# A change to a kernel

A Trainium2 kernel in Tile for eight cores. Each change is traced through the code before it is run; then its result is given, and at the end why.

## The inputs

From the reference program:

~~~python
kernel_name = 'mk_pixart_resid_d1_seqx_r2_48d257'
~~~

The reference program's inputs, by name, type and shape, before any split over the cores:

~~~text
x: bfloat16 [8, 512, 512]
ctx_1024: bfloat16 [8, 512, 512]
cond_1024: bfloat16 [8, 512]
L0_xcond_fusion_W: bfloat16 [512, 1024]
L0_xcond_fusion_b: bfloat16 [512]
L0_xcond_ln_gamma: bfloat16 [512]
L0_xcond_ln_beta: bfloat16 [512]
L0_ffn_W_fc: bfloat16 [2048, 512]
L0_ffn_ln_w: bfloat16 [2048]
L0_ffn_ln_b: bfloat16 [2048]
L0_ffn_W_proj: bfloat16 [512, 2048]
~~~

## The kernel

This version passes the check below. Lines that stand in the diff are not repeated here, as marked.

~~~python
import concourse.bass as bass
import concourse.tile as tile
from concourse import mybir
from concourse.masks import make_identity
AF = mybir.ActivationFunctionType
# ... lines 6 to 11 stand in the diff
        "x": (MESH, None, None),
        "L0_xcond_fusion_W": (MESH, None),
        "L0_xcond_fusion_b": (MESH,),
        "L0_ffn_W_fc": (MESH, None),
        "L0_ffn_W_proj": (None, MESH),
        "L0_ffn_ln_w": (MESH,),
        "L0_ffn_ln_b": (MESH,),
    }
def kernel(tc, ins, outs):
    nc = tc.nc
    out = outs[0]
    x, ctx, cond = ins["x"], ins["ctx_1024"], ins["cond_1024"]
    gam, bet = ins["L0_xcond_ln_gamma"], ins["L0_xcond_ln_beta"]
    GROUPS = [list(range(8))]
    pid = nc.sync.partition_id()
    with tc.sbuf_pool(name="cst", bufs=1) as cst, \
            tc.sbuf_pool(name="sm", bufs=4) as sm, \
            tc.psum_pool(name="pu", bufs=1) as pu:
        wk_cm = tc.sbuf_pool(name="wka", bufs=2)
        wk = wk_cm.__enter__()
        def ps_bf(tag="prep", bufs=1):
            return pu.tile([128, 1024], BF, name=tag, bufs=bufs)
        def ps_f(tag="prep", bufs=1):
            return pu.tile([128, 512], F32, name=tag, bufs=bufs)
        def ps_u(d):
            return ps_f("u%d" % d, 2)
        x_sb = cst.tile([128, 4, 512], BF, name="x_sb")
        xv = x[0].rearrange("(t p) d -> p t d", p=128)
        nc.scalar.dma_start(out=x_sb[:, 0:2, :], in_=xv[:, 0:2, :])
        nc.sync.dma_start(out=x_sb[:, 2:4, :], in_=xv[:, 2:4, :])
        ctx0 = wk.tile([128, 4, 512], BF, name="big0", bufs=1)
        nc.scalar.dma_start(out=ctx0[:], in_=ctx[0].rearrange("(t p) i -> p t i", p=128))
        lA = pid // 4 + 1
        rowu = (pid % 4) * 128
        wall = cst.tile([128, 2, 512], BF, name="wall")
        gcol = cst.tile([128, 4], BF, name="gcol")
        bcol_ = cst.tile([128, 4], BF, name="bcol")
        c0row = cst.tile([128, 512], BF, name="c0row")
        gb2 = cst.tile([128, 512], BF, name="gb2")
        nc.gpsimd.memset(c0row[:], 0.0)
        nc.gpsimd.memset(gb2[:], 0.0)
        cbc = cst.tile([128, 3], BF, name="cbc")
        wfu = cst.tile([64, 2, 512], BF, name="wfu")
        fc_mine = cst.tile([128, 2, 512], BF, name="fc_mine")
        pr_mine = cst.tile([128, 4, 256], BF, name="pr_mine")
        lnw = cst.tile([128, 2], BF, name="lnw")
        lnb = cst.tile([128, 2], BF, name="lnb")
        def ld(o, i):
# ... lines 60 to 74 stand in the diff
        ld(lnb[:], ins["L0_ffn_ln_b"].rearrange("(t p) -> p t", p=128))
        ident = cst.tile([128, 128], BF, name="ident")
        make_identity(nc, ident[:])
        identf = cst.tile([128, 128], F32, name="identf")
        ones = cst.tile([128, 512], BF, name="ones")
        nc.vector.memset(ones[:], 1.0)
        warm = sm.tile([128, 1], BF, name="warm", bufs=1)
        nc.scalar.activation(warm[:], ones[:, 0:1], AF.Sigmoid)
# ... lines 83 to 92 stand in the diff
        nc.vector.memset(inv2048[:], 1.0 / 2048)
        onesf = cst.tile([128, 128], F32, name="onesf")
        nc.gpsimd.memset(onesf[:], 1.0)
        mhalf = cst.tile([128, 8], F32, name="mhalf")
        nc.gpsimd.memset(mhalf[:], -0.5)
        dg = cst.tile([128, 4, 128], BF, name="dg")
        gf = cst.tile([128, 4], F32, name="gf")
        cT_m = cst.tile([128, 2, 4, 128], BF, name="cT_m")
        fu_m = cst.tile([128, 2, 4, 64], BF, name="fu_m")
        cTA = cst.tile([128, 8, 4, 128], BF, name="cTA")
        cTB = cst.tile([128, 8, 4, 128], BF, name="cTB")
        fusT = cst.tile([128, 8, 2, 4, 64], BF, name="fusT")
        brow_m = cst.tile([2, 320], BF, name="brow_m")
        brow = cst.tile([128, 8, 320], BF, name="brow")
        nc.gpsimd.memset(brow[:], 0.0)
        nbt = {}
        for i in range(8):
            nbt[i] = cst.tile([128, 256], BF, name="nbt%d" % i)
        fcT_m = cst.tile([128, 4, 256], BF, name="fcT_m")
        fcT = cst.tile([128, 8, 4, 256], BF, name="fcT")
        prT_m = cst.tile([128, 2, 512], BF, name="prT_m")
        prT = cst.tile([128, 8, 2, 512], BF, name="prT")
        asum_m = cst.tile([128, 2], F32, name="asum_m")
        asum = cst.tile([128, 8, 2], F32, name="asum")
        cc_m = cst.tile([128, 4, 2], F32, name="cc_m")
        ccg = cst.tile([128, 8, 4, 2], F32, name="ccg")
        with tc.collective(replica_groups=GROUPS, sems=8,
                           shared_outs=[cTA[:], cTB[:], fusT[:], brow[0:2], fcT[:], prT[:], asum[:], ccg[:]]) as cc:
            S = cc.sems
            def gather(dst, src, pat, sem):
                cc.remote_dma_broadcast_einops(dst, src, remote_sem=sem, repeat=pat)
                cc.wait_inc(sem, 16, acquire=[dst])
            def rstd_of(var, n):
                ve = sm.tile([128, 4], F32, name="ve")
                nc.vector.tensor_scalar(ve[:, 0:n], var, 1e-5, None, ALU.add)
# ... lines 128 to 155 stand in the diff
                    for k in range(4):
                        nc.tensor.transpose(p[:, k * 128:(k + 1) * 128], wall[:, u, k * 128:(k + 1) * 128], ident[:])
                else:
                    for i in range(2):
# ... lines 160 to 191 stand in the diff
                    o = i * 256
                    for k in range(4):
                        rhs = wT[:, u, o + k * n:o + (k + 1) * n].rearrange("p (o f) -> p o f", o=1).to_broadcast([128, 4, n])
                        nc.tensor.matmul(q[:, o:o + 4 * n], ng[:, k:k + 1].to_broadcast([128, 128]), rhs, start=(k == 0), stop=False)
                    for k in range(4):
# ... lines 197 to 209 stand in the diff
                p = ps_f()
                for u in range(2):
                    nc.tensor.matmul(p[0:2, u * 128:(u + 1) * 128], cb[:, u, :], ident[:], start=True, stop=False)
                    for k in range(4):
                        nc.tensor.matmul(p[0:2, u * 128:(u + 1) * 128], bt2[:, k, :], wT[:, u, k * 128:(k + 1) * 128], start=False, stop=(k == 3))
                nc.tensor.matmul(p[0:2, 256:320], cb[0:64, 2, :], ident[0:64, 0:64], start=True, stop=False)
                for i in range(8):
# ... lines 217 to 301 stand in the diff
                if l == 3:
                    return cTB[:, h, k, :]
                return cTA[:, (l - 1) * 4 + h, k, :]
            def bcol(l, h):
# ... lines 306 to 440 stand in the diff
            nc.scalar.activation(xn2[:], x2[:, t, :], AF.Identity, bias=nmr[:], scale=rs[:, 0:1])
            p = ps_bf("res%d" % (t % 2))
# ... lines 443 to 463 stand in the diff
                gg = g[:, s, hg * 4:hg * 4 + 4, :]
                for ip in range(2):
                    u = pu.tile([128, 2, 256], F32, name="u%d" % ip, bufs=2)
                    for i in range(2):
                        h = hg * 4 + ip * 2 + i
# ... lines 469 to 474 stand in the diff
                    sq = wk.tile([128, 4, 256], BF, name="sqg")
# ... lines 476 to 490 stand in the diff
                    st = ps_f()
                    for b in range(2):
                        for q, acc in enumerate((accg, accq)):
                            for k in range(4):
                                nc.tensor.matmul(st[:, q * 2 + b:q * 2 + b + 1], acc[:, k, b * 128:(b + 1) * 128], inv2048[:], start=(k == 0), stop=(k == 3))
                    nm = sm.tile([128, 2], F32, name="nm")
                    nc.vector.tensor_scalar(nm[:], st[:, 0:2], -1.0, None, ALU.mult)
                    m2 = sm.tile([128, 2], F32, name="m2b")
                    nc.vector.tensor_tensor(m2[:], nm[:], nm[:], ALU.mult)
                    ve = sm.tile([128, 2], F32, name="veb")
                    nc.vector.scalar_tensor_tensor(ve[:], st[:, 2:4], 1e-5, m2[:], ALU.add, ALU.subtract)
                    rr = sm.tile([128, 2], F32, name="rrb")
                    nc.gpsimd.tensor_tensor(rr[:], ve[:], mhalf[:, 0:2], ALU.pow)
                o = ps_u(t % 2)
                for h in range(16):
                    nc.tensor.matmul(o[:], g[:, s, h, tb * 128:(tb + 1) * 128], prT[:, h // 2, h % 2, :], start=(h == 0), stop=(h == 15))
                t1 = wk.tile([128, 512], F32, name="t1")
                nc.vector.scalar_tensor_tensor(t1[:], c12[:, 0, :], nm[:, tb:tb + 1], o[:], ALU.mult, ALU.add)
                nc.vector.scalar_tensor_tensor(om[:, t, :], t1[:], rr[:, tb:tb + 1], x2c[:, t, :], ALU.mult, ALU.add)
                cc.remote_dma_broadcast_einops(og[:, :, t, :], om[:, t, :], remote_sem=S[t], repeat="R p f -> S p R f")
                cc.wait_inc(S[t], 16, acquire=[og[:, :, t, :]])
                eng = nc.sync if t % 2 == 0 else nc.scalar
                eng.dma_start(out=out[:, t * 128:(t + 1) * 128, :].rearrange("b p d -> p b d"), in_=og[:, :, t, :])
        wk_cm.__exit__(None, None, None)
~~~

## The check

Each version is built for the chip and then run in the instruction-level simulator with its race detector on. The run must end, and the outputs must be finite and agree with the reference within bounds. A version can fail by a data race, a semaphore race, a deadlock, NaN or inf, wrong values, a read of memory that it has not written, or a refusal by the build. The simulator fills memory that was never written with NaN and refuses most reads of bytes that still belong to an earlier tile. Tile gives a tile its slot at its first write; tiles of one tag take their slots in the order in which the code first writes them, while other ready work may be reordered; a deadlock over slots is found when the kernel is built. The race detector takes semaphore waits and drains, with what follows from them, as order. Queue order serves between TensorE's matmuls and transposes, except in the row-tile case below; on another engine it does not order a compute instruction's write after an earlier compute instruction's read, whatever the distance. It also counts as data races, when nothing orders them, two engines on one PSUM bank and 32-partition quadrant, reads included; two matmuls from different row tiles of one tiling mode into one bank and quadrant; and two Pool instructions in which different Q7 cores both read or both write the same 16 partitions, the cores being counted from each operand's start partition. A wait on an engine's compute instruction covers its earlier compute instructions. Most reads of SBUF or PSUM bytes last written under another tensor's name are refused, padding included.

## Change 1, to the kernel above

~~~diff
--- before.py
+++ after.py
@@ -6,6 +6,7 @@
 ALU = mybir.AluOpType
 BF = mybir.dt.bfloat16
 F32 = mybir.dt.float32
+ET = mybir.EngineType
 MESH = ("core_a", "core_b", "hbm")
 def input_shard_spec():
     return {
@@ -60,15 +61,15 @@
             nc.sync.dma_start(out=o, in_=i)
         ld(wall[:, 0, :], ctx[bass.ds(lA, 1), bass.ds(rowu, 128), :].rearrange("l p i -> p (l i)"))
         ld(gcol[:], gam.rearrange("(t p) -> p t", p=128))
-        ld(bcol_[:], bet.rearrange("(t p) -> p t", p=128))
         ld(c0row[0:1, :], cond[0:1, :])
+        ld(fc_mine[:], ins["L0_ffn_W_fc"].rearrange("(t p) d -> p t d", p=128))
+        ld(pr_mine[:], ins["L0_ffn_W_proj"].rearrange("(t p) h -> p t h", p=128))
         ld(wall[:, 1, :], ctx[3, bass.ds(rowu, 128), :])
         ld(wfu[:], ins["L0_xcond_fusion_W"].rearrange("p (l i) -> p l i", l=2))
+        ld(bcol_[:], bet.rearrange("(t p) -> p t", p=128))
         ld(cbc[:, 0:1], cond[bass.ds(lA, 1), bass.ds(rowu, 128)].rearrange("l p -> p l"))
         ld(cbc[:, 1:2], cond[3:4, bass.ds(rowu, 128)].rearrange("l p -> p l"))
         ld(cbc[0:64, 2:3], ins["L0_xcond_fusion_b"].rearrange("(p o) -> p o", o=1))
-        ld(fc_mine[:], ins["L0_ffn_W_fc"].rearrange("(t p) d -> p t d", p=128))
-        ld(pr_mine[:], ins["L0_ffn_W_proj"].rearrange("(t p) h -> p t h", p=128))
         ld(gb2[0:1, :], gam.rearrange("(o h) -> o h", o=1))
         ld(gb2[1:2, :], bet.rearrange("(o h) -> o h", o=1))
         ld(lnw[:], ins["L0_ffn_ln_w"].rearrange("(t p) -> p t", p=128))
@@ -83,10 +84,9 @@
         wp = ps_f("res1")
         for _ in range(6):
             nc.tensor.matmul(wp[:], ones[:, 0:128], ones[:], start=True, stop=True)
-        for t in range(4):
-            nc.tensor.matmul(wp[:], ones[:, 0:128], x_sb[:, t, :], start=True, stop=True)
-        for t in range(4):
-            nc.tensor.matmul(wp[:], ones[:, 0:128], ctx0[:, t, :], start=True, stop=True)
+        def keep_warm(n):
+            for _ in range(n):
+                nc.tensor.matmul(wp[:], ones[:, 0:128], ones[:], start=True, stop=True)
         inv512 = cst.tile([128, 1], BF, name="inv512")
         nc.vector.memset(inv512[:], 1.0 / 512)
         inv2048 = cst.tile([128, 1], BF, name="inv2048")
@@ -128,28 +128,44 @@
                 rs = sm.tile([128, 4], F32, name="rs")
                 nc.gpsimd.tensor_tensor(rs[:, 0:n], ve[:, 0:n], mhalf[:, 0:n], ALU.pow)
                 return rs
-            order = tc.manual_schedule(engines={mybir.EngineType.DVE, mybir.EngineType.Activation})
+            order = tc.manual_schedule(engines={ET.DVE, ET.Activation, ET.PE, ET.Pool})
             order.__enter__()
+            idh = cst.tile([128, 128], BF, name="idh")
+            cb = cst.tile([128, 3, 2], BF, name="cb")
+            bt2 = cst.tile([128, 4, 2], BF, name="bt2")
+            ng = cst.tile([128, 4], BF, name="ng")
+            wT = wk.tile([128, 3, 512], BF, name="wT", bufs=1)
+            W0 = cst.tile([128, 4, 512], BF, name="W0")
+            c12 = cst.tile([128, 2, 512], F32, name="c12")
+            xb = cst.tile([128, 4, 512], BF, name="xb")
+            wb = cst.tile([128, 2, 2], BF, name="wb")
+            lnwf = cst.tile([128, 2], F32, name="lnwf")
+            th = cst.tile([128, 2], F32, name="th")
+            nth = cst.tile([128, 2], F32, name="nth")
             st6 = sm.tile([128, 4, 6], F32, name="bst")
             mv = sm.tile([128, 4, 2], F32, name="mv")
             xn = wk.tile([128, 4, 512], BF, name="big1", bufs=1)
-            for t in range(4):
+            xT = {}
+            def bn(t):
                 nc.vector.bn_stats(st6[:, t, :], x_sb[:, t, :])
                 nc.vector.bn_aggr(mv[:, t, :], st6[:, t, :])
-                if t == 1:
-                    rs01 = rstd_of(mv[:, 0:2, 1], 2)
-            for t in range(2):
-                nc.vector.tensor_scalar(xn[:, t, :], x_sb[:, t, :], mv[:, t, 0:1], rs01[:, t:t + 1], ALU.subtract, ALU.mult)
-            rs23 = rstd_of(mv[:, 2:4, 1], 2)
-            W0 = cst.tile([128, 4, 512], BF, name="W0")
-            for kp in range(2):
+            def xnorm(t, rs):
+                nc.vector.tensor_scalar(xn[:, t, :], x_sb[:, t, :], mv[:, t, 0:1], rs[:, t % 2:t % 2 + 1], ALU.subtract, ALU.mult)
+            def w0_T(kp):
                 p = ps_bf(("prep", "res0")[kp])
                 for i in range(2):
                     for t in range(4):
                         nc.tensor.transpose(p[:, i * 512 + t * 128:i * 512 + (t + 1) * 128],
                                             ctx0[:, t, (kp * 2 + i) * 128:(kp * 2 + i + 1) * 128], ident[:])
-                nc.scalar.copy(W0[:, kp * 2:kp * 2 + 2, :], p[:])
-            wT = wk.tile([128, 3, 512], BF, name="wT", bufs=1)
+                return p
+            def xT_T(c):
+                xT[c] = cst.tile([128, 4, 256], BF, name="xT%d" % c)
+                p = ps_bf("u0", 2)
+                for k in range(4):
+                    for t in range(2):
+                        o = k * 256 + t * 128
+                        nc.tensor.transpose(p[:, o:o + 128], xn[:, 2 * c + t, k * 128:(k + 1) * 128], ident[:])
+                return p
             def row_T(u):
                 p = ps_bf("u1", 2)
                 if u < 2:
@@ -160,32 +176,44 @@
                         for k in range(4):
                             o = (i * 4 + k) * 64
                             nc.tensor.transpose(p[:, o:o + 64], wfu[:, i, k * 128:(k + 1) * 128], ident[0:64, 0:64])
-                nc.scalar.copy(wT[:, u, :], p[:, 0:512])
-            row_T(0)
-            row_T(1)
-            xT = {}
-            for c in range(2):
-                if c == 1:
-                    for t in range(2, 4):
-                        nc.vector.tensor_scalar(xn[:, t, :], x_sb[:, t, :], mv[:, t, 0:1], rs23[:, t - 2:t - 1], ALU.subtract, ALU.mult)
-                xT[c] = cst.tile([128, 4, 256], BF, name="xT%d" % c)
-                p = ps_bf("u0", 2)
-                for k in range(4):
-                    for t in range(2):
-                        o = k * 256 + t * 128
-                        nc.tensor.transpose(p[:, o:o + 128], xn[:, 2 * c + t, k * 128:(k + 1) * 128], ident[:])
-                nc.vector.tensor_copy(xT[c][:, 0:2, :], p[:, 0:512])
-                nc.scalar.copy(xT[c][:, 2:4, :], p[:, 512:1024])
-            row_T(2)
-            order.__exit__(None, None, None)
+                return p
+            bn(0)
+            bn(1)
+            rs01 = rstd_of(mv[:, 0:2, 1], 2)
+            bn(2)
+            xnorm(0, rs01)
+            xnorm(1, rs01)
+            bn(3)
+            rs23 = rstd_of(mv[:, 2:4, 1], 2)
+            pA, pB = w0_T(0), w0_T(1)
+            nc.scalar.copy(W0[:, 0:2, :], pA[:])
+            nc.vector.tensor_copy(W0[:, 2:4, :], pB[:])
+            p = xT_T(0)
+            nc.vector.tensor_copy(xT[0][:, 0:2, :], p[:, 0:512])
+            nc.scalar.copy(xT[0][:, 2:4, :], p[:, 512:1024])
+            keep_warm(2)
+            xnorm(2, rs23)
+            xnorm(3, rs23)
+            p = row_T(0)
+            nc.scalar.copy(wT[:, 0, :], p[:, 0:512])
+            p = xT_T(1)
+            nc.vector.tensor_copy(xT[1][:, 0:2, :], p[:, 0:512])
+            nc.scalar.copy(xT[1][:, 2:4, :], p[:, 512:1024])
+            for k, w in enumerate((fc_mine, pr_mine)):
+                junk = wk.tile([128, 1024], BF, name="qpos", bufs=1)
+                nc.scalar.activation(junk[:], w[:], AF.Abs, accum_out=asum_m[:, k:k + 1])
+            gather(asum[:], asum_m[:], "R p f -> S p R f", S[4])
+            nc.vector.tensor_copy(gf[:], gcol[:])
+            for h in range(4):
+                nc.vector.tensor_scalar(dg[:, h, :], ident[:], gf[:, h:h + 1], None, ALU.mult)
+            nc.vector.tensor_scalar(ng[:], gcol[:], -1.0 / 512, None, ALU.mult)
+            nc.vector.tensor_copy(identf[:], ident[:])
+            nc.vector.tensor_scalar(idh[:], ident[:], 0.5, None, ALU.mult)
             for i in range(8):
                 nc.gpsimd.memset(nbt[i][:], 0.0)
-            cb = cst.tile([128, 3, 2], BF, name="cb")
-            bt2 = cst.tile([128, 4, 2], BF, name="bt2")
             nc.gpsimd.memset(cb[:], 0.0)
             nc.gpsimd.memset(bt2[:], 0.0)
-            ng = cst.tile([128, 4], BF, name="ng")
-            def prep_unit(u, dst):
+            def unit(u, dst):
                 q = ps_f("u1", 2)
                 n, parts = (128, 1) if u < 2 else (64, 2)
                 for i in range(parts):
@@ -197,13 +225,7 @@
                         sl = slice(o + k * n, o + (k + 1) * n)
                         nc.tensor.matmul(q[:, sl], dg[:, k, :], wT[:, u, sl], start=False, stop=(k == 3))
                 nc.scalar.copy(dst, q[:])
-            def prep_ctx():
-                nc.vector.tensor_copy(gf[:], gcol[:])
-                for h in range(4):
-                    nc.vector.tensor_scalar(dg[:, h, :], ident[:], gf[:, h:h + 1], None, ALU.mult)
-                nc.vector.tensor_scalar(ng[:], gcol[:], -1.0 / 512, None, ALU.mult)
-                prep_unit(0, cT_m[:, 0, :, :])
-                gather(cTA[:], cT_m[:, 0, :, :], "R p k f -> S p R k f", S[0])
+            def bias_rows():
                 nc.vector.tensor_copy(cb[:, 0:2, 0], cbc[:, 0:2])
                 nc.vector.tensor_copy(cb[0:64, 2, 0:1], cbc[0:64, 2:3])
                 nc.vector.tensor_copy(bt2[:, :, 1], bcol_[:])
@@ -217,85 +239,75 @@
                     nc.tensor.matmul(p[0:2, 256:320], bt2[:, i % 4, :], wT[:, 2, i * 64:(i + 1) * 64], start=False, stop=(i == 7))
                 nc.vector.tensor_copy(brow_m[:], p[0:2, 0:320])
                 gather(brow[0:2, :, :], brow_m[:], "R p f -> S p R f", S[3])
-            def prep_ctx2():
-                prep_unit(1, cT_m[:, 1, :, :])
-                gather(cTB[:], cT_m[:, 1, :, :], "R p k f -> S p R k f", S[1])
-                prep_unit(2, fu_m[:])
-                gather(fusT[:], fu_m[:], "R p l k f -> S p R l k f", S[2])
-            def prep_asum():
-                for k, w in enumerate((fc_mine, pr_mine)):
-                    junk = wk.tile([128, 1024], BF, name="qpos", bufs=1)
-                    nc.scalar.activation(junk[:], w[:], AF.Abs, accum_out=asum_m[:, k:k + 1])
-                gather(asum[:], asum_m[:], "R p f -> S p R f", S[4])
-            c12 = cst.tile([128, 2, 512], F32, name="c12")
-            xb = cst.tile([128, 4, 512], BF, name="xb")
-            def prep_ffn():
-                nc.vector.tensor_copy(identf[:], ident[:])
-                idh = cst.tile([128, 128], BF, name="idh")
-                nc.vector.tensor_scalar(idh[:], ident[:], 0.5, None, ALU.mult)
+            def thresholds():
                 as2 = sm.tile([128, 2], F32, name="as2")
                 nc.vector.tensor_reduce(as2[:], asum[:].rearrange("p r f -> p f r"), mybir.AxisListType.X, ALU.add)
                 thp = ps_f()
                 nc.tensor.matmul(thp[:, 0:2], onesf[:], as2[:], start=True, stop=True)
-                th = cst.tile([128, 2], F32, name="th")
-                nth = cst.tile([128, 2], F32, name="nth")
                 nc.vector.tensor_scalar(th[:], thp[:, 0:2], 0.5 / (2048 * 512), 0.5e-6, ALU.mult, ALU.add)
                 nc.vector.tensor_scalar(th[:], th[:], 1.0 + 2.0 ** -22, None, ALU.mult)
                 nc.vector.tensor_scalar(nth[:], th[:], -1.0, None, ALU.mult)
-                sg = {}
-                for w, src in enumerate((fc_mine, pr_mine)):
-                    for i, b in enumerate((nth, th)):
-                        if i == 0:
-                            sgt = wk.tile([128, 2, 1024], BF, name="big%d" % w, bufs=1)
-                        sg[w, i] = sgt[:, i, :]
-                        nc.scalar.activation(sg[w, i], src[:].rearrange("p a b -> p (a b)"), AF.Sign, bias=b[:, w:w + 1])
-                def sgn_T(p, po, w, o):
-                    for i in range(2):
-                        nc.tensor.matmul(p[:, po:po + 128], sg[w, i][:, o:o + 128], idh[:], start=(i == 0), stop=(i == 1))
-                for kp in range(2):
-                    p = ps_f()
-                    for k in range(2):
-                        for t in range(2):
-                            sgn_T(p, k * 256 + t * 128, 0, t * 512 + (kp * 2 + k) * 128)
-                    nc.scalar.copy(fcT_m[:, kp * 2:kp * 2 + 2, :], p[:])
-                gather(fcT[:], fcT_m[:], "R p k f -> S p R k f", S[5])
-                prQ = wk.tile([128, 2, 512], BF, name="prQ", bufs=1)
-                wb = cst.tile([128, 2, 2], BF, name="wb")
+            sg = {}
+            def signs(w, i):
+                if i == 0:
+                    sg[w] = wk.tile([128, 2, 1024], BF, name="big%d" % w, bufs=1)
+                src = (fc_mine, pr_mine)[w]
+                nc.scalar.activation(sg[w][:, i, :], src[:].rearrange("p a b -> p (a b)"), AF.Sign, bias=(nth, th)[i][:, w:w + 1])
+            def sgn_T(p, po, w, o):
+                for i in range(2):
+                    nc.tensor.matmul(p[:, po:po + 128], sg[w][:, i, o:o + 128], idh[:], start=(i == 0), stop=(i == 1))
+            def fc_T(kp):
+                p = ps_f()
+                for k in range(2):
+                    for t in range(2):
+                        sgn_T(p, k * 256 + t * 128, 0, t * 512 + (kp * 2 + k) * 128)
+                nc.scalar.copy(fcT_m[:, kp * 2:kp * 2 + 2, :], p[:])
+                if kp == 1:
+                    gather(fcT[:], fcT_m[:], "R p k f -> S p R k f", S[5])
+            def ln_cols():
                 nc.vector.tensor_copy(wb[:, :, 0], lnw[:])
                 nc.vector.tensor_copy(wb[:, :, 1], lnb[:])
-                lnwf = cst.tile([128, 2], F32, name="lnwf")
                 nc.vector.tensor_copy(lnwf[:], lnw[:])
-                for j in range(2):
-                    p = ps_f()
-                    for t in range(4):
-                        sgn_T(p, t * 128, 1, t * 256 + j * 128)
-                    nc.scalar.copy(prQ[:, j, :], p[:])
-                    nc.scalar.mul(prT_m[:, j, :], p[:], lnwf[:, j:j + 1])
-                gather(prT[:], prT_m[:], "R p j f -> S p R j f", S[6])
+            prQd = {}
+            def pr_T(j):
+                p = ps_f()
+                if j == 0:
+                    prQd[0] = wk.tile([128, 2, 512], BF, name="qpos", bufs=1)
+                prQ = prQd[0]
+                for t in range(4):
+                    sgn_T(p, t * 128, 1, t * 256 + j * 128)
+                nc.scalar.copy(prQ[:, j, :], p[:])
+                nc.scalar.mul(prT_m[:, j, :], p[:], lnwf[:, j:j + 1])
+                if j == 1:
+                    gather(prT[:], prT_m[:], "R p j f -> S p R j f", S[6])
+            def cc_cols():
                 ccp = ps_f()
+                prQ = prQd[0]
                 for dt in range(4):
                     for j in range(2):
                         nc.tensor.matmul(ccp[:, dt * 2:dt * 2 + 2], prQ[:, j, dt * 128:(dt + 1) * 128], wb[:, j, :], start=(j == 0), stop=(j == 1))
                 nc.vector.tensor_copy(cc_m[:], ccp[:, 0:8])
                 gather(ccg[:], cc_m[:], "R p j f -> S p R j f", S[7])
-            def prep_late():
-                ccs = sm.tile([128, 8], F32, name="ccs")
-                nc.vector.tensor_reduce(ccs[:], ccg[:].rearrange("p r j f -> p (j f) r"), mybir.AxisListType.X, ALU.add)
-                for q in range(2):
-                    bc = ps_f()
-                    for dt in range(4):
-                        nc.tensor.matmul(bc[:, dt * 128:(dt + 1) * 128], ccs[:, dt * 2 + q:dt * 2 + q + 1].to_broadcast([128, 128]), identf[:], start=True, stop=True)
-                    nc.scalar.copy(c12[:, q, :], bc[:])
-                fb = ps_f()
-                nc.tensor.matmul(fb[:], ones[:, 0:128], brow[:, :, 256:320], start=True, stop=True)
-                for t in range(4):
-                    nc.vector.tensor_tensor(xb[:, t, :], fb[:], x_sb[:, t, :], ALU.add)
+            ccs = cst.tile([128, 8], F32, name="ccs")
+            def c_row(q):
+                if q == 0:
+                    nc.vector.tensor_reduce(ccs[:], ccg[:].rearrange("p r j f -> p (j f) r"), mybir.AxisListType.X, ALU.add)
+                bc = ps_f()
+                for dt in range(4):
+                    nc.tensor.matmul(bc[:, dt * 128:(dt + 1) * 128], ccs[:, dt * 2 + q:dt * 2 + q + 1].to_broadcast([128, 128]), identf[:], start=True, stop=True)
+                nc.scalar.copy(c12[:, q, :], bc[:])
+            fbt = {}
+            def x_bias(t):
+                if t == 0:
+                    fbt[0] = ps_f()
+                    nc.tensor.matmul(fbt[0][:], ones[:, 0:128], brow[:, :, 256:320], start=True, stop=True)
+                nc.vector.tensor_tensor(xb[:, t, :], fbt[0][:], x_sb[:, t, :], ALU.add)
             inp = {(d, c): xT[c] for d in range(2) for c in range(2)}
             nbp = {}
             rfin, rsfin = {}, {}
-            carry = {}
             for d in range(2):
                 rsfin[d] = cst.tile([128, 4], F32, name="rsf%d" % d)
+            stt = pu.tile([128, 2, 256], F32, name="st", bufs=1)
             def wcol(l, k, h):
                 if l == 0:
                     return W0[:, k, h * 128:(h + 1) * 128]
@@ -306,135 +318,232 @@
                 if l == 3:
                     return brow[:, h, 128:256]
                 return brow[:, (l - 1) * 4 + h, 0:128]
-            def gates(l, d, c):
-                res = []
-                t_in = inp[d, c]
-                for hp in range(2):
-                    u = ps_u(d)
-                    for i in range(2):
-                        h = hp * 2 + i
-                        us = u[:, i * 256:(i + 1) * 256]
-                        for k in range(4):
-                            nc.tensor.matmul(us, wcol(l, k, h), t_in[:, k, :], start=(k == 0), stop=False)
-                        brw = c0row[:, h * 128:(h + 1) * 128] if l == 0 else bcol(l, h)
-                        nc.tensor.matmul(us, brw, ones[:, 0:256], start=False, stop=True)
+            steps = {}
+            class Step:
+                def __init__(self, i):
+                    self.i = i
+                    self.l, self.ci, self.d = i // 4, (i % 4) // 2, i % 2
+                    self.c = self.ci if self.d == 0 else 1 - self.ci
+                    self.own_gates = i < 2 or i >= 4
+                    self.gt = {} if self.own_gates else steps[3 - i].gt
+                    self.u, self.sc, self.sq = {}, {}, {}
+                def g_pe(self, hp, i):
+                    l, d, c = self.l, self.d, self.c
+                    if i == 0:
+                        self.u[hp] = ps_u(0 if l == 0 else d)
+                    h = hp * 2 + i
+                    us = self.u[hp][:, i * 256:(i + 1) * 256]
+                    brw = c0row[:, h * 128:(h + 1) * 128] if l == 0 else bcol(l, h)
+                    nc.tensor.matmul(us, brw, ones[:, 0:256], start=True, stop=False)
+                    for k in range(4):
+                        nc.tensor.matmul(us, wcol(l, k, h), inp[d, c][:, k, :], start=False, stop=(k == 3))
+                def g_act(self, hp):
+                    u = self.u[hp]
                     a_t = wk.tile([128, 512], F32, name="a_t", bufs=8)
                     b_t = wk.tile([128, 512], BF, name="b_t", bufs=8)
                     th_ = wk.tile([128, 512], BF, name="th_", bufs=3)
                     nc.scalar.activation(a_t[:], u[:], AF.Sigmoid, scale=-1.0)
                     nc.scalar.activation(th_[:], u[:], AF.Tanh)
+                    z = None
                     if hp == 0:
                         z = wk.tile([128, 512], BF, name="z")
                         nc.scalar.activation(z[:], u[:], AF.Sigmoid)
-                        nc.vector.tensor_scalar(a_t[:], a_t[:], 1e-8, None, ALU.max)
+                    self.gt[hp] = (a_t, b_t, th_, z)
+                def d_max(self, hp):
+                    a_t = self.gt[hp][0]
+                    nc.vector.tensor_scalar(a_t[:], a_t[:], 1e-8, None, ALU.max)
+                def d_mul(self, hp):
+                    a_t, b_t, th_, z = self.gt[hp]
+                    if hp == 0:
                         nc.vector.tensor_tensor(b_t[:], z[:], th_[:], ALU.mult)
-                        op1 = ALU.add
                     else:
                         nc.vector.scalar_tensor_tensor(b_t[:], a_t[:], 1.0, th_[:], ALU.subtract, ALU.mult)
-                        nc.vector.tensor_scalar(a_t[:], a_t[:], 1e-8, None, ALU.max)
-                        op1 = ALU.subtract
-                    res.append((a_t, b_t, op1))
-                return res
-            def scan(dst, d, a, b, op1, init):
-                if d == 0:
+                def scan(self, hp, i):
+                    l, d = self.l, self.d
+                    a_t, b_t = self.gt[hp][0:2]
+                    if hp == 0 and i == 0:
+                        pool = cst if l == 3 else wk
+                        self.r = pool.tile([128, 4, 256], BF, name="r%d%d%s" % (d, self.c, "f" if l == 3 else ""))
+                    if i == 0:
+                        self.sc[hp] = self.r[:, hp * 2:hp * 2 + 2, :] if l == 0 else wk.tile([128, 2, 256], BF, name="sc", bufs=6)
+                    last = 255 if d == 0 else 0
+                    init = 0.0 if self.ci == 0 else steps[self.i - 2].sc[hp][:, i, last:last + 1]
+                    op1 = ALU.add if hp == 0 else ALU.subtract
+                    dst, a, b = self.sc[hp][:, i, :], a_t[:, i * 256:(i + 1) * 256], b_t[:, i * 256:(i + 1) * 256]
+                    if d == 1:
+                        dst, a, b = dst[:, ::-1], a[:, ::-1], b[:, ::-1]
                     nc.vector.tensor_tensor_scan(dst, a, b, init, ALU.mult, op1)
-                else:
-                    nc.vector.tensor_tensor_scan(dst[:, ::-1], a[:, ::-1], b[:, ::-1], init, ALU.mult, op1)
-            def step(l, d, ci, gt=None):
-                c = ci if d == 0 else 1 - ci
-                last = 255 if d == 0 else 0
-                if gt is None:
-                    gt = gates(l, d, c)
-                pool = cst if l == 3 else wk
-                r = pool.tile([128, 4, 256], BF, name="r%d%d%s" % (d, c, "f" if l == 3 else ""))
-                st = stt[:, d, :]
-                scs = []
-                for hp in range(2):
-                    a_t, b_t, op1 = gt[hp]
-                    sc = r[:, hp * 2:hp * 2 + 2, :] if l == 0 else wk.tile([128, 2, 256], BF, name="sc", bufs=6)
+                def r_pe(self, hp):
+                    if self.l == 0:
+                        return
+                    d, c = self.d, self.c
+                    self.rp = ps_f("res%d" % d)
+                    nc.tensor.matmul(self.rp[:], ident[:], self.sc[hp][:].rearrange("p a b -> p (a b)"), start=True, stop=False)
                     for i in range(2):
+                        h = hp * 2 + i
                         sl = slice(i * 256, (i + 1) * 256)
-                        init = 0.0 if ci == 0 else carry[d, hp][:, i, last:last + 1]
-                        scan(sc[:, i, :], d, a_t[:, sl], b_t[:, sl], op1, init)
-                    scs.append(sc)
-                    if l > 0:
-                        rp = ps_f("res%d" % d)
-                        nc.tensor.matmul(rp[:], ident[:], sc[:].rearrange("p a b -> p (a b)"), start=True, stop=False)
-                        for i in range(2):
-                            h = hp * 2 + i
-                            sl = slice(i * 256, (i + 1) * 256)
-                            nc.tensor.matmul(rp[:, sl], dg[:, h, :], inp[d, c][:, h, :], start=False, stop=False)
-                            nc.tensor.matmul(rp[:, sl], gb2[:, h * 128:(h + 1) * 128], nbp[d, c][:], start=False, stop=(i == 1))
-                        nc.scalar.copy(r[:, hp * 2:hp * 2 + 2, :], rp[:])
-                    sq = wk.tile([128, 2, 256], BF, name="sq", bufs=6)
-                    nc.scalar.activation(sq[:], r[:, hp * 2:hp * 2 + 2, :], AF.Square)
-                    if hp == 0:
-                        sq0 = sq
-                for hp in range(2):
-                    carry[d, hp] = scs[hp]
-                for sb in range(2):
-                    bl = slice(sb * 128, (sb + 1) * 128)
-                    for k in range(4):
-                        nc.tensor.matmul(st[:, sb:sb + 1], r[:, k, bl], inv512[:], start=(k == 0), stop=(k == 3))
-                    for k in range(4):
-                        q = sq0 if k < 2 else sq
-                        nc.tensor.matmul(st[:, 2 + sb:3 + sb], q[:, k % 2, bl], inv512[:], start=(k == 0), stop=(k == 3))
-                ss = sm.tile([128, 4], F32, name="ss")
-                nc.vector.tensor_copy(ss[:], st[:, 0:4])
-                m2 = sm.tile([128, 2], F32, name="m2")
-                nc.vector.tensor_tensor(m2[:], ss[:, 0:2], ss[:, 0:2], ALU.mult)
-                ve = sm.tile([128, 2], F32, name="vs")
-                nc.vector.scalar_tensor_tensor(ve[:], ss[:, 2:4], 1e-5, m2[:], ALU.add, ALU.subtract)
-                if l == 3:
-                    nc.gpsimd.tensor_tensor(rsfin[d][:, 2 * c:2 * c + 2], ve[:], mhalf[:, 0:2], ALU.pow)
-                    rfin[d, c] = r
-                    return
-                AB = sm.tile([128, 2, 3], BF, name="AB")
-                nc.gpsimd.memset(AB[:, :, 2], 1.0)
-                nc.gpsimd.tensor_tensor(AB[:, :, 0], ve[:], mhalf[:, 0:2], ALU.pow)
-                nc.vector.scalar_tensor_tensor(AB[:, :, 1], ss[:, 0:2], -1.0, AB[:, :, 0], ALU.mult, ALU.mult)
-                for sb in range(2):
-                    nc.tensor.matmul(st[:, sb * 128:(sb + 1) * 128], AB[:, sb, 0:1].to_broadcast([128, 128]), ident[:], start=True, stop=True)
-                bcs = wk.tile([128, 1, 256], BF, name="bcs", bufs=4)
-                nc.scalar.copy(bcs[:, 0, :], st)
-                tt = wk.tile([128, 4, 256], BF, name="t%d%d" % (d, c))
-                nc.vector.tensor_tensor(tt[:], r[:], bcs[:].to_broadcast([128, 4, 256]), ALU.mult)
-                for sb in range(2):
-                    nc.tensor.matmul(st[0:2, sb * 128:(sb + 1) * 128], AB[:, sb, 1:3], ident[:], start=True, stop=True)
-                nb = nbt[(d * 2 + c) * 2 + l % 2]
-                nc.scalar.copy(nb[0:2, :], st[0:2, :])
-                inp[d, c], nbp[d, c] = tt, nb
-            stt = pu.tile([128, 2, 256], F32, name="st", bufs=1)
-            g0 = {0: gates(0, 0, 0)}
-            prep_ctx()
-            g0[1] = gates(0, 0, 1)
-            prep_ctx2()
-            prep_asum()
-            for l in range(4):
-                for ci in range(2):
-                    for d in range(2):
-                        step(l, d, ci, g0[ci if d == 0 else 1 - ci] if l == 0 else None)
-                if l == 0:
-                    prep_ffn()
-                if l == 2:
-                    prep_late()
+                        nc.tensor.matmul(self.rp[:, sl], dg[:, h, :], self.tin[:, h, :], start=False, stop=False)
+                        nc.tensor.matmul(self.rp[:, sl], gb2[:, h * 128:(h + 1) * 128], self.nbin[:], start=False, stop=(i == 1))
+                def r_act(self, hp):
+                    if self.l > 0:
+                        nc.scalar.copy(self.r[:, hp * 2:hp * 2 + 2, :], self.rp[:])
+                    self.sq[hp] = wk.tile([128, 2, 256], BF, name="sq", bufs=6)
+                    nc.scalar.activation(self.sq[hp][:], self.r[:, hp * 2:hp * 2 + 2, :], AF.Square)
+                def stats(self):
+                    st = stt[:, self.d, :]
+                    for sb in range(2):
+                        bl = slice(sb * 128, (sb + 1) * 128)
+                        for k in range(4):
+                            nc.tensor.matmul(st[:, sb:sb + 1], self.r[:, k, bl], inv512[:], start=(k == 0), stop=(k == 3))
+                        for k in range(4):
+                            nc.tensor.matmul(st[:, 2 + sb:3 + sb], self.sq[k // 2][:, k % 2, bl], inv512[:], start=(k == 0), stop=(k == 3))
+                def t_ss(self):
+                    self.ss = sm.tile([128, 4], F32, name="ss")
+                    nc.vector.tensor_copy(self.ss[:], stt[:, self.d, 0:4])
+                def t_m2(self):
+                    self.m2 = sm.tile([128, 2], F32, name="m2")
+                    nc.vector.tensor_tensor(self.m2[:], self.ss[:, 0:2], self.ss[:, 0:2], ALU.mult)
+                def t_ve(self):
+                    ve = sm.tile([128, 2], F32, name="vs")
+                    nc.vector.scalar_tensor_tensor(ve[:], self.ss[:, 2:4], 1e-5, self.m2[:], ALU.add, ALU.subtract)
+                    if self.l == 3:
+                        nc.gpsimd.tensor_tensor(rsfin[self.d][:, 2 * self.c:2 * self.c + 2], ve[:], mhalf[:, 0:2], ALU.pow)
+                        rfin[self.d, self.c] = self.r
+                        return
+                    self.AB = sm.tile([128, 2, 3], BF, name="AB")
+                    nc.gpsimd.memset(self.AB[:, :, 2], 1.0)
+                    nc.gpsimd.tensor_tensor(self.AB[:, :, 0], ve[:], mhalf[:, 0:2], ALU.pow)
+                def t_ab(self):
+                    nc.vector.scalar_tensor_tensor(self.AB[:, :, 1], self.ss[:, 0:2], -1.0, self.AB[:, :, 0], ALU.mult, ALU.mult)
+                def t_bc(self):
+                    for sb in range(2):
+                        nc.tensor.matmul(stt[:, self.d, sb * 128:(sb + 1) * 128], self.AB[:, sb, 0:1].to_broadcast([128, 128]), ident[:], start=True, stop=True)
+                def t_bcs(self):
+                    self.bcs = wk.tile([128, 1, 256], BF, name="bcs", bufs=4)
+                    nc.scalar.copy(self.bcs[:, 0, :], stt[:, self.d, :])
+                def t_t(self):
+                    tt = wk.tile([128, 4, 256], BF, name="t%d%d" % (self.d, self.c))
+                    nc.vector.tensor_tensor(tt[:], self.r[:], self.bcs[:].to_broadcast([128, 4, 256]), ALU.mult)
+                    inp[self.d, self.c] = tt
+                def t_nrow(self):
+                    for sb in range(2):
+                        nc.tensor.matmul(stt[0:2, self.d, sb * 128:(sb + 1) * 128], self.AB[:, sb, 1:3], ident[:], start=True, stop=True)
+                def t_nb(self):
+                    nb = nbt[(self.d * 2 + self.c) * 2 + self.l % 2]
+                    nc.scalar.copy(nb[0:2, :], stt[0:2, self.d, :])
+                    nbp[self.d, self.c] = nb
+            def get(i):
+                return steps.get(i)
+            extra = {
+                0: [lambda: unit(0, cT_m[:, 0, :, :]),
+                    lambda: gather(cTA[:], cT_m[:, 0, :, :], "R p k f -> S p R k f", S[0]),
+                    lambda: bias_rows()],
+                1: [lambda: unit(1, cT_m[:, 1, :, :]),
+                    lambda: gather(cTB[:], cT_m[:, 1, :, :], "R p k f -> S p R k f", S[1]),
+                    lambda: thresholds(), lambda: signs(0, 0), lambda: signs(0, 1)],
+                2: [lambda: fc_T(0), lambda: fc_T(1), lambda: ln_cols(), lambda: signs(1, 0), lambda: signs(1, 1)],
+                3: [lambda: unit(2, fu_m[:]),
+                    lambda: gather(fusT[:], fu_m[:], "R p l k f -> S p R l k f", S[2])],
+                4: [lambda: pr_T(0)],
+                5: [lambda: pr_T(1)],
+                6: [lambda: cc_cols()],
+                9: [lambda: c_row(0)],
+                10: [lambda: c_row(1)],
+                11: [lambda: x_bias(0)], 12: [lambda: x_bias(1)], 13: [lambda: x_bias(2)], 14: [lambda: x_bias(3)],
+            }
+            steps[0] = Step(0)
+            for hp in range(2):
+                for i in range(2):
+                    steps[0].g_pe(hp, i)
+                steps[0].g_act(hp)
+            for u in (1, 2):
+                p = row_T(u)
+                nc.scalar.copy(wT[:, u, :], p[:, 0:512])
+            for i in range(16):
+                A, B, C = steps[i], get(i - 1), get(i - 2)
+                if C is not None and C.l == 3:
+                    C = None
+                N = None
+                if i + 1 < 16:
+                    steps[i + 1] = Step(i + 1)
+                    N = steps[i + 1] if steps[i + 1].own_gates else None
+                    if steps[i + 1].l > 0:
+                        steps[i + 1].tin, steps[i + 1].nbin = inp[steps[i + 1].d, steps[i + 1].c], nbp[steps[i + 1].d, steps[i + 1].c]
+                if B:
+                    B.r_pe(1)
+                if A.own_gates:
+                    A.d_max(0)
+                    A.d_mul(0)
+                if N:
+                    N.g_pe(0, 0)
+                A.scan(0, 0)
+                if C:
+                    C.t_ab()
+                    C.t_bc()
+                if N:
+                    N.g_pe(0, 1)
+                A.scan(0, 1)
+                if B:
+                    B.r_act(1)
+                if C:
+                    C.t_bcs()
+                if B:
+                    B.stats()
+                A.r_pe(0)
+                if N:
+                    N.g_act(0)
+                if A.own_gates:
+                    A.d_mul(1)
+                if C:
+                    C.t_t()
+                if A.own_gates:
+                    A.d_max(1)
+                if B:
+                    B.t_ss()
+                A.scan(1, 0)
+                if B:
+                    B.t_m2()
+                A.scan(1, 1)
+                if B:
+                    B.t_ve()
+                if C:
+                    C.t_nrow()
+                    C.t_nb()
+                if N:
+                    N.g_pe(1, 0)
+                    N.g_pe(1, 1)
+                A.r_act(0)
+                if N:
+                    N.g_act(1)
+                for f in extra.get(i, ()):
+                    f()
+        last = steps[15]
+        last.r_pe(1)
+        last.r_act(1)
+        last.stats()
+        last.t_ss()
+        last.t_m2()
+        last.t_ve()
         wk_cm.__exit__(None, None, None)
         wk_cm = tc.sbuf_pool(name="wkb", bufs=2, reuse_waits="tile")
         wk = wk_cm.__enter__()
         x2 = wk.tile([128, 4, 512], F32, name="x2", bufs=1)
         x2c = x2
         x2T = wk.tile([128, 4, 512], BF, name="x2T", bufs=1)
-        def fuse(d, t):
+        def fuse(d, t, first):
             f = ps_u(t % 2)
             for k in range(4):
                 nc.tensor.matmul(f[:], rfin[d, t // 2][:, k, (t % 2) * 128:(t % 2 + 1) * 128], fusT[:, :, d, k, :], start=(k == 0), stop=(k == 3))
-            nc.vector.scalar_tensor_tensor(x2[:, t, :], f[:], rsfin[d][:, t:t + 1], xb[:, t, :] if d == 0 else x2[:, t, :], ALU.mult, ALU.add)
-        for t in range(4):
-            fuse(0, t)
-        order = tc.manual_schedule(engines={mybir.EngineType.DVE})
-        order.__enter__()
-        pend = []
-        def norm(t, mv, rs):
+            nc.vector.scalar_tensor_tensor(x2[:, t, :], f[:], rsfin[d][:, t:t + 1], xb[:, t, :] if first else x2[:, t, :], ALU.mult, ALU.add)
+        nrm = {}
+        def bnx(t):
+            st6 = sm.tile([128, 6], F32, name="bst2")
+            mv = sm.tile([128, 2], F32, name="mv2")
+            nc.vector.bn_stats(st6[:], x2[:, t, :])
+            nc.vector.bn_aggr(mv[:], st6[:])
+            nrm[t] = (mv, rstd_of(mv[:, 1:2], 1))
+        def normT(t):
+            mv, rs = nrm[t]
             nmr = sm.tile([128, 1], F32, name="nmr")
             nc.vector.scalar_tensor_tensor(nmr[:], mv[:, 0:1], -1.0, rs[:, 0:1], ALU.mult, ALU.mult)
             xn2 = wk.tile([128, 512], BF, name="xn2")
@@ -443,21 +552,24 @@
             for k in range(4):
                 nc.tensor.transpose(p[:, k * 128:(k + 1) * 128], xn2[:, k * 128:(k + 1) * 128], ident[:])
             nc.scalar.copy(x2T[:, :, t * 128:(t + 1) * 128], p[:, 0:512])
-        for t in range(4):
-            fuse(1, t)
-            st6 = sm.tile([128, 6], F32, name="bst")
-            mv = sm.tile([128, 2], F32, name="mv")
-            nc.vector.bn_stats(st6[:], x2[:, t, :])
-            nc.vector.bn_aggr(mv[:], st6[:])
-            rs = rstd_of(mv[:, 1:2], 1)
-            pend.append((t, mv, rs))
-            if t > 0:
-                norm(*pend.pop(0))
-        norm(*pend.pop(0))
-        nc.scalar.activation(warm[:], rsfin[1][:, 0:1], AF.Gelu)
+        fuse(1, 2, True)
+        fuse(1, 3, True)
+        fuse(0, 2, False)
+        bnx(2)
+        fuse(0, 3, False)
+        bnx(3)
+        nc.scalar.activation(warm[:], rsfin[1][:, 2:3], AF.Gelu)
+        normT(2)
+        fuse(0, 0, True)
+        normT(3)
+        fuse(0, 1, True)
+        fuse(1, 0, False)
+        bnx(0)
+        fuse(1, 1, False)
+        bnx(1)
         g = wk.tile([128, 2, 16, 256], BF, name="g", bufs=1)
         gst = {}
-        for s in range(2):
+        for s in (1, 0):
             accg = wk.tile([128, 4, 256], BF, name="accg")
             accq = wk.tile([128, 4, 256], BF, name="accq")
             for hg in range(4):
@@ -469,6 +581,8 @@
                         for k in range(4):
                             nc.tensor.matmul(u[:, i, :], fcT[:, h // 2, k, (h % 2) * 128:(h % 2 + 1) * 128], x2T[:, k, s * 256:(s + 1) * 256], start=(k == 0), stop=(k == 3))
                     nc.scalar.activation(gg[:, ip * 2:ip * 2 + 2, :], u[:], AF.Gelu)
+                if s == 1 and hg in (0, 1):
+                    normT(hg)
                 if hg == 0:
                     nc.scalar.activation(accq[:], gg, AF.Square)
                 else:
@@ -476,15 +590,16 @@
                     nc.scalar.activation(sq[:], gg, AF.Square)
                     nc.vector.tensor_tensor(accq[:], accq[:], sq[:], ALU.add)
                     nc.vector.tensor_tensor(accg[:], g[:, s, 0:4, :] if hg == 1 else accg[:], gg, ALU.add)
+                if s == 1:
+                    t = (2, 3, 0, 1)[hg]
+                    nc.vector.tensor_tensor(x2[:, t, :], x2[:, t, :], c12[:, 1, :], ALU.add)
             gst[s] = (accg, accq)
         order.__exit__(None, None, None)
-        for t in range(4):
-            nc.vector.tensor_tensor(x2c[:, t, :], x2[:, t, :], c12[:, 1, :], ALU.add)
         og = wk.tile([128, 8, 4, 512], BF, name="og", bufs=1)
         with tc.collective(replica_groups=GROUPS, sems=4, shared_outs=[og[:]]) as cc:
             S = cc.sems
             om = wk.tile([128, 4, 512], BF, name="om", bufs=1)
-            for t in range(4):
+            for n, t in enumerate((2, 3, 0, 1)):
                 s, tb = t // 2, t % 2
                 if tb == 0:
                     accg, accq = gst[s]
~~~

### Trace

1. The diff, hunk by hunk.
 - `ET` alias.
 - Loads: `bcol_`, `fc_mine` and `pr_mine` change place among the `ld` calls. Destinations and sources are the same.
 - Warm-up: eight matmuls on `x_sb`/`ctx0` go. `keep_warm` writes `wp`, tag `res1`.
 - Manual order: DVE and Activation, now also PE and Pool. It runs from prep to the end of the FFN loop, past the exit of the first collective and of pool `wka`.
 - Prep: `bn`, `xnorm`, `w0_T` (`prep`, `res0`), `xT_T` (`u0`), `row_T` (`u1`), `asum` gathered first (S[4]).
 - Weight prep is split into functions. `prQ` moves to tag `qpos`, `ccs` to `cst`.
 - Recurrence: class `Step`, 16 steps, a software pipeline over A, B, C, N with `extra` closures. Tags: `a_t`, `b_t`, `th_`, `z`, `sc`, `sq`, `bcs`, `r..`, `t..`, `u0/u1`, `res0/res1`, `st`.
 - Tail: `fuse` order, `bnx`/`normT`, s in (1, 0), in-place `x2` add, output order 2, 3, 0, 1.

2. Loads. `junk` activations read `fc_mine` and `pr_mine`, each filled whole by its own `ld`. `c0row[0:1, :]` and `gb2[0:2]` still follow full memsets. The semaphore used by each gather remains its own: S[0] cTA, S[1] cTB, S[2] fusT, S[3] brow, S[4] asum, S[5] fcT, S[6] prT, S[7] ccg, one increment and one wait of 16 each. Trace order is identical on all cores, so every peer sends before it waits. Closed.

3. Does `wp` block `res1` under PE order? Its last write is `keep_warm(2)` in prep. The next `res1` tile is `r_pe` of step 5 (d=1, l=1). Nothing reads `wp`, and its last write precedes that first write. PSUM tags: prep 1, res0 1, res1 1, u0 2, u1 2, st 1, so eight banks, as before.

4. Prep slots. `pA` and `pB` are in different tags, so both may be live. `pB` on VectorE is bf16 from PSUM into SBUF, which the Trainium skill permits as a read at element alignment. `xT_T(0)` and `xT_T(1)` use the two `u0` slots; step 0's two `u` tiles take them after the copies. `xnorm(2, rs23)` indexes `t % 2`, columns 0 and 1, which `rstd_of(..., 2)` wrote. `dg` and `ng` are written before `unit(0)`; `cb`, `bt2` and `nbt` are memset before their partial writes. `idh` and `identf` are written before `fc_T` and `c_row`.

5. Tags reused across roles. `big0`: `ctx0` is last read by `w0_T(1)`; `sg[0]` is written at i=1. `big1`: `xn` is last read by `xT_T(1)`; `sg[1]` is written at i=2. `qpos`: two `junk` tiles with no readers, then `prQ`, also 2048 bytes per partition. `cc_cols` at i=6 reads `prQ` halves written by `pr_T(0)` at i=4 and `pr_T(1)` at i=5. No byte is read under the old name.

6. Step indices. i=0: l0, d0, c0. i=1: d1, c1. i=2: d0, c1, sharing `steps[1].gt`. i=3: d1, c0, sharing `steps[0].gt`. The chunks agree. For i≥4, step i needs the output of step i-4 (same d and c). That step is C at iteration i-2, where `t_t` sets `inp` and `t_nb` sets `nbp`. Step i is created and its `tin`/`nbin` are taken at iteration i-1. For i=4: step 0's `t_t` comes in iteration 2, and `N.g_pe` in iteration 3. For i=15: step 11 comes in iteration 13, used in 14. Closed.

7. Could a slot tag deadlock under fixed order? This needs a tile first written before the last use, in program order, of the tile whose slot it takes.
 - `th_` (3): at `N.g_act(0)` live are A's hp1 and N's hp0; A's hp0 was read by `d_mul(0)`. Two.
 - `z` (2): A's is consumed before N's is written.
 - `a_t`/`b_t` (8): steps 0 and 1 hold at most four of each through step 3; step 4 adds two.
 - `sc` (6): at i=6, step 4's two carries, step 5's two and step 6's two make exactly six. At i=7 the first new write takes the slot of step 4 hp0, last read by step 6's `scan(0, 0)` and `scan(0, 1)` and by `r_pe(0)`. Free.
 - `sq` (6), `bcs` (4), `AB`/`ss` (4) hold at most two or three.
 - `r..`/`t..` (2): the l=2 tile replaces the l=0 one, whose last readers are in l=1 steps or earlier.
 - `res0`/`res1` (1): `A.r_pe(0)` is read by `A.r_act(0)` in the same iteration; `B.r_pe(1)` for that d comes in the next one, read by `B.r_act(1)`. B and A have different d.
 - `prep`: `fbt[0]` lives from i=11 to 14; `c_row` ended at i=10 and no other `ps_f()` falls between.
 So the traced sequence is itself a complete serial schedule.

8. Accumulation bits. The Trainium skill (PSUM page) says a `first_mm` matmul clears the bits of its whole bank on the quadrants it writes. In `g_pe`, the i=0 half finishes with `k == 3` before the i=1 half starts in that bank; interleaved PE work goes to other banks. In `stt` both directions share one bank: `C.t_bc`, `B.stats` and `C.t_nrow` are each made of complete groups, so a later clear strikes no open group. `rp` has one start over all 512 columns.

9. Does the shared `st` bank mix values or collide? Iteration order is `C.t_bc`, `C.t_bcs` read, `B.stats`, `B.t_ss` read, `C.t_nrow`, `C.t_nb` read. C and B have opposite d, so no value is overwritten before its read. The cross-engine accesses are to one tile, where Tile serializes same-bank pairs. Closed for value and collision.

10. Values in the scans. `d_mul(1)` runs before `d_max(1)`, so `a-1` still uses the unclamped gate as before; for hp 0 the product uses only `z` and `th_`. Steps 2 and 3 skip these since `own_gates` is false. The carry is `steps[i-2].sc[hp][:, i, last]`: same d, ci=0, written two iterations earlier. At l=0 `sc` is a slice of `r`, still live. The bias matmul first merely reorders the sum.

11. Gather consumers. `brow` is gathered at i=0 and first read by step 4 at iteration 3, `cTA` likewise. `asum` is acquired before `thresholds`. `cTB` comes at i=1 and is used at l=3. `ccg` comes at i=6, used at i=9. `fusT`, `fcT` and `prT` precede the tail. Each read follows its `wait_inc` with `acquire`.

12. Scope. `last.r_pe(1)` onward is outside the collective, touching `dg`, `gb2`, `sc` and `stt` only. The methods resolve `wk` to the old pool there, since reassignment comes after. Entering the manual order inside the collective and leaving it later is unusual nesting; no printed line makes that an error.

13. Tail. `warm` reads `rsfin[1][:, 2:3]`, written by step 13 (d1, c1). `fuse(1, 2, True)` precedes `fuse(0, 2, False)`; t=0 and 1 use the other order and also begin with `xb`. s=1 reads `x2T` columns 256:512 after `normT(2)` and `normT(3)`; `normT(0)` and `normT(1)` fill columns 0:256 at hg 0 and 1, before s=0. The adds at hg 0..3 hit t=2, 3, 0, 1: t=0 is added after its `normT`, t=1 likewise. Four `mv2` and `rs` tiles are live in four slots. In the output loop, t=2 and t=0 have `tb == 0`, so `gst[1]` then `gst[0]` are loaded. Each S[t] is used once.

14. Space. `prQ` loses a 2 KiB tag of its own; the added small tags total a few hundred bytes. No sum is needed.

15. No step leaves a fault. The riskiest access is the seventh `sc` write at i=7 under fixed engine order; `init = 0.0 if self.ci == 0 else steps[self.i - 2].sc[hp][:, i, last:last + 1]` shows that the old tile's last reader was step 6. The remaining doubt is the manual order spanning the collective's and pool's exit. The forecast is a pass.

Verdict before the run: it passes the check (chance of passing: 79 in 100).

### Result

The version passed the check.

## Why change 1 passed

A near version deadlocked:

~~~text
concourse.bass_interp.DeadlockException: Deadlock detected!
Core 0, ins I-1840, BassTilePoolBoundary (release boundary of pool wka) from kernel.py::520 deadlocked waiting for instruction I-1879, InstMatmult from kernel.py::399 to complete in instruction I-1840
Core 0, ins I-1840, BassTilePoolBoundary (release boundary of pool wka) from kernel.py::520 deadlocked waiting for instruction I-1880, InstMatmult from kernel.py::399 to complete in instruction I-1840
Core 0, ins I-1840, BassTilePoolBoundary (release boundary of pool wka) from kernel.py::520 deadlocked waiting for instruction I-2743, BassTileRelease from test.py::541 to start in instruction I-1840
[cut]
~~~

From that version to this one:

~~~diff
--- before.py
+++ after.py
@@ -518,4 +518,11 @@
                 for f in extra.get(i, ()):
                     f()
+        last = steps[15]
+        last.r_pe(1)
+        last.r_act(1)
+        last.stats()
+        last.t_ss()
+        last.t_m2()
+        last.t_ve()
         wk_cm.__exit__(None, None, None)
         wk_cm = tc.sbuf_pool(name="wkb", bufs=2, reuse_waits="tile")
@@ -546,15 +553,8 @@
                 nc.tensor.transpose(p[:, k * 128:(k + 1) * 128], xn2[:, k * 128:(k + 1) * 128], ident[:])
             nc.scalar.copy(x2T[:, :, t * 128:(t + 1) * 128], p[:, 0:512])
-        last = steps[15]
-        last.r_pe(1)
-        last.r_act(1)
         fuse(1, 2, True)
         fuse(1, 3, True)
-        last.stats()
-        last.t_ss()
         fuse(0, 2, False)
-        last.t_m2()
         bnx(2)
-        last.t_ve()
         fuse(0, 3, False)
         bnx(3)
~~~

The change could most easily have broken where step 15's second half is drained at the close of pool `wka`. `last.r_act(1)` makes `self.sq[hp] = wk.tile(... name="sq", bufs=6)`, and `wk` is looked up when the method is called. Here the call stands before `wk_cm.__exit__`, so this tile, like `sq[0]` and `sc`, belongs to `wka`, and every read of them is issued before the pool closes.

In the near version the same calls stood after `wkb` was opened. `sq[0]` was then a `wka` tile and `sq[1]` a `wkb` tile. `stats` reads both: `self.sq[k // 2]` takes `sq[0]` for k = 0, 1 and `sq[1]` for k = 2, 3, for each `sb`. The message says that the boundary releasing `wka` waits for two `InstMatmult` of one source line; counting from the hunk headers, that line is the `self.sq[k // 2]` matmul. The pair is likely the `sb` = 1 reads of `sq[0]`. In the manual PE order they stand behind the `sb` = 0 reads of `sq[1]`, whose Square must wait for the boundary. That closes the cycle.

The rule comes from the message and the code: the boundary waits for the old pool's users, here two readers, and none of them may stand behind work that waits for the boundary.

On a chip. No chip run of this version is shown, and a pass in the simulator leaves that open.

The trace in hindsight. Step 12 decided it: the methods still resolve `wk` to the old pool because the reassignment comes after. It did not follow what a later call would do.

Step 12 is false in "touching `dg`, `gb2`, `sc` and `stt` only". The calls also make and write `sq`, write `r`, use the `res1` tile, read `ident`, `inv512` and `mhalf`, and write `ss`, `m2`, `vs` and `rsfin`. The omitted `sq` is the tile on which the near version locks.

Step 13 is false, harmlessly, in "Four `mv2` and `rs` tiles are live in four slots": `normT(2)` and `normT(3)` read the first two of each before `bnx(0)` and `bnx(1)` write the next two, so at most two of each are live at once. These other counts recompute: six `sc` slots at i=6, eight PSUM banks, 2048 bytes for `qpos`. The pass settles, for the build and the simulator, the doubt in steps 12 and 15 about the manual order spanning the exits of the collective and the pool.

To carry over. When a software pipeline's last stage is drained near a pool change under a manual engine order, check which pool each late `wk.tile` call resolves to, and that no reader of the old pool's tiles stands behind work that needs the new pool.
